# A change to a kernel

A Trainium2 kernel in raw Bass. Each change is traced through the code before it is run; then its result is given, and at the end why.

## The inputs

From the reference program:

~~~python
kernel_name = 'mk_gps_d2_gnn_r32_300b6e'
~~~

The reference program's inputs, by name, type and shape:

~~~text
x: float32 [3125, 256]
src: int32 [53125]
dst: int32 [53125]
edge_weight: float32 [53125]
L0_gnn_W: float32 [256, 256]
L0_gnn_b: float32 [256]
L0_mix_w_qkv: float32 [1536, 256]
L0_mix_w_out: float32 [256, 512]
L0_mix_b_out: float32 [256]
L0_ffn_Wr: float32 [256, 8]
L0_ffn_br: float32 [8]
L0_ffn_W1: float32 [8, 256, 512]
L0_ffn_b1: float32 [8, 512]
L0_ffn_W2: float32 [8, 512, 256]
L0_ffn_b2: float32 [8, 256]
L0_ffn_gamma: float32 [256]
L0_ffn_beta: float32 [256]
L1_gnn_W1a: float32 [256, 512]
L1_gnn_b1a: float32 [512]
L1_gnn_W1b: float32 [512, 512]
L1_gnn_b1b: float32 [512]
L1_gnn_W2a: float32 [512, 512]
L1_gnn_b2a: float32 [512]
L1_gnn_W2b: float32 [512, 256]
L1_gnn_b2b: float32 [256]
L1_gnn_eps1: float32 []
L1_gnn_eps2: float32 []
L1_mix_t: float32 [4]
L1_mix_w_qkv: float32 [256, 384]
L1_mix_mem_kv: float32 [2, 4, 32, 4]
L1_mix_w_out: float32 [128, 256]
L1_mix_b_out: float32 [256]
L1_mix_g_out: float32 [256]
L1_mix_g_pre: float32 [256]
L1_ffn_router_w1: float32 [256, 128]
L1_ffn_router_b1: float32 [128]
L1_ffn_router_w2: float32 [128, 6]
L1_ffn_router_b2: float32 [6]
L1_ffn_expert_w1: float32 [6, 256, 256]
L1_ffn_expert_b1: float32 [6, 256]
L1_ffn_expert_w2: float32 [6, 256, 256]
L1_ffn_expert_b2: float32 [6, 256]
L1_ffn_expert_w3: float32 [6, 256, 256]
L1_ffn_expert_b3: float32 [6, 256]
~~~

## The kernel

This version passes the check below. Parts that the changes do not touch are left out, as marked.

~~~python
from contextlib import ExitStack
import concourse.bass as bass
from concourse import mybir
F32 = mybir.dt.float32
F16 = mybir.dt.float16
BF16 = mybir.dt.bfloat16
I32 = mybir.dt.int32
U32 = mybir.dt.uint32
ALU = mybir.AluOpType
ACT = mybir.ActivationFunctionType
AX = mybir.AxisListType.X
P = 128
NODES, D = 3125, 256
EDGES = 53125
T = -(-NODES // P)
# ... lines 16 to 20 left out
ROUNDS = C // U
# ... lines 22 to 46 left out
CELL_RING = 4
# ... lines 48 to 60 left out
        self.eng, self.sem, self.n = eng, sem, 0
# ... lines 62 to 69 left out
def build(nc, a, out):
    with ExitStack() as ctx:
        def sb(name, shape, dt=F32):
            return ctx.enter_context(nc.sbuf_tensor(name, shape, dt))
        def sem(name):
            return ctx.enter_context(nc.semaphore(name))
        X = sb("X", [P, T, D])
        NN = sb("NN", [P, 2 * T * D])
# ... lines 78 to 84 left out
        WA = sb("WA", [P, 5120])
        WB = sb("WB", [P, 3072])
        onehot = sb("onehot", [P, 2 * U, P])
        src_i = sb("src_i", [P, C + U], I32)
        cur = sb("cur", [P, 2 * U], I32)
        rel = sb("rel", [P, C + U])
        wgt = sb("wgt", [P, C + U])
        base_i = sb("base_i", [1, ROUNDS], I32)
        first_base = sb("first_base", [1, ROUNDS], mybir.dt.uint16)
        passes_i = sb("passes_i", [1, 1], I32)
        general_i = sb("general_i", [1, 1], I32)
        slab_base = sb("slab_base", [1, SLABS], I32)
        late_offset = sb("late_offset", [1, 16], I32)
        ident = sb("ident", [P, P])
        ones = sb("ones", [P, P])
        iota_w = sb("iota_w", [P, P])
        small = sb("small", [P, 896])
        bias_b = sb("bias_b", [P, D])
        ps = [ctx.enter_context(nc.psum_tensor(f"ps{i}", [P, 512], F32)) for i in range(8)]
        TA, EDGE, TV, PACC = ps[0:3], ps[3:5], ps[5:7], ps[7]
        stats = small[:, 0:150].rearrange("p (t s) -> p t s", s=6)
        mv = small[:, 150:200].rearrange("p (t s) -> p t s", s=2)
        rstd = small[:, 200:225]
        valid = small[:, 225:250]
        iota_p = small[:, 250:251]
        sc = small[:, 256:640]
        eps_c = small[:, 251:253]
        cols = small[:, 640:896]
        adjacency = nc.dram_tensor("adjacency", (SLABS, P, T, SLABW), BF16, kind="Internal").ap()
        table = [nc.dram_tensor(f"table{i}", (NP, HID if i == 3 else D), F32, kind="Internal").ap()
                 for i in range(4)]
        pa_full, pa_free = sem("pa_full"), sem("pa_free")
        pv_full, pv_free = sem("pv_full"), sem("pv_free")
        dve_step, act_step, pool_step = sem("dve_step"), sem("act_step"), sem("pool_step")
        x_zeroed, x_loaded = sem("x_zeroed"), sem("x_loaded")
        edges_loaded, dst_loaded = sem("edges_loaded"), sem("dst_loaded")
        wa_loaded = [sem("wa0_loaded"), sem("wa1_loaded")]
        wb_loaded = sem("wb_loaded")
        ranges_ready, range_mm, diag_ready = sem("ranges_ready"), sem("range_mm"), sem("diag_ready")
        xn_ready, nt_ready = sem("xn_ready"), sem("nt_ready")
        edge_wait = sem("edge_wait")
        idx_ready = [sem(f"idx_ready{h}") for h in range(4)]
        gathered = [[sem(f"gathered{h}_{k}") for k in range(RING[h + 1] * U // 2)] for h in range(4)]
        onehot_ready = [sem(f"onehot_ready{h}") for h in range(5)]
        product_done = [sem(f"product_done{h}") for h in range(5)]
        added = [sem(f"added{h}") for h in range(5)]
        pass_ready = [sem(f"pass_ready{h}") for h in range(5)]
        table_sbuf = [sem(f"table_sbuf{h}") for h in range(4)]
        table_written = [sem(f"table_written{h}") for h in range(3)]
        row_stored = [sem(f"row_stored{i}") for i in range(4)]
        hidden_hi, hidden_rest, hidden_mid, hidden_lo = sem("hidden_hi"), sem("hidden_rest"), sem("hidden_mid"), sem("hidden_lo")
        chunk_done, hidden_added = sem("chunk_done"), sem("hidden_added")
        at_ready = sem("at_ready")
        out_stored = sem("out_stored")
        stored_ready = sem("stored_ready")
        kv_ready, kv_normed, kv_used = sem("kv_ready"), sem("kv_normed"), sem("kv_used")
        wkv_centred = sem("wkv_centred")
        mix_mm, mix_sb = sem("mix_mm"), sem("mix_sb")
        bias_loaded = sem("bias_loaded")
        route_mm, route_sb = sem("route_mm"), sem("route_sb")
        expert_loaded = sem("expert_loaded")
        w2_scaled, w2b_loaded = sem("w2_scaled"), sem("w2b_loaded")
        w2a_loaded, q_normed, q_in = sem("w2a_loaded"), sem("q_normed"), sem("q_in")
        rn_ready, norm_asked = sem("rn_ready"), sem("norm_asked")
        experts_loaded = [sem("experts0_loaded"), sem("experts1_loaded")]
        experts_gathered = [sem("expert0_gathered"), sem("expert1_gathered")]
        idx0_ready = sem("idx0_ready")
        cols_loaded, b2_loaded = sem("cols_loaded"), sem("b2_loaded")
        w1_loaded, w1_used = sem("w1_loaded"), sem("w1_used")
        qk_ready, stream_ready, w2_gathered = sem("qk_ready"), sem("stream_ready"), sem("w2_gathered")
# ... lines 155 to 160 stand in the diff
        hi_ready, rest_ready, mid_ready, lo_ready = sem("hi_ready"), sem("rest_ready"), sem("mid_ready"), sem("lo_ready")
        piece_loaded = [sem(f"piece_loaded{i}") for i in range(4)]
        piece_used, slab_half, dense_added = sem("piece_used"), sem("slab_half"), sem("dense_added")
        def load(eng, dst, src, s):
            eng.dma_start(dst, src).then_inc(s, 16)
        block = ctx.enter_context(nc.Block())
        wkvT = WA[:, 0:2048].rearrange("p (c n) -> p c n", n=1024)
        wq = WA[:, 2048:3072].rearrange("p (j f) -> p j f", f=D)
        woT = WA[:, 3072:4096].rearrange("p (j f) -> p j f", f=D)
        wgT = WA[:, 4096:4608].rearrange("p (c f) -> p c f", f=D)
        mixM = WA[:, 4608:5120].rearrange("p (c f) -> p c f", f=D)
        w1g = WA[:, 0:2048].rearrange("p (e c f) -> p e c f", c=KC, f=HID)
        w2g = WA[:, 2048:4096].rearrange("p (e c f) -> p e c f", c=HC, f=D)
        hG = AS[:, 0:2 * 8 * GROUP * P].rearrange("p (b c n) -> p b c n", c=8, n=GROUP * P)
        rflat = rows[:, :, :].rearrange("p u d -> p (u d)")
        b2g = rflat[:, 0:512].rearrange("p (e f) -> p e f", f=D)
        gamma_b, beta_b, b2c = AS[:, 10240:10496], AS[:, 10496:10752], rflat[:, 0:256]
        ybar = rflat[:, 0:256].rearrange("p (c m) -> p c m", m=P)
        slab = NN[:, 0:5100].bitcast(BF16).rearrange("p (t n) -> p t n", n=SLABW)
        cells = NN[:, 5100:6100].bitcast(BF16).rearrange("p (b n) -> p b n", n=CELLS)
        sources_in = NN[:, 6100:6356].bitcast(BF16).rearrange("p (b n) -> p b n", n=P)
        iota500 = WB[:, 2310:2560].bitcast(F16)
        pieces = [v.bitcast(BF16).rearrange("p (t n) -> p t n", n=SLABW) for v in (
            onehot[:, 0:8, :].rearrange("p u n -> p (u n)")[:, 0:1020],
            onehot[:, 8:16, :].rearrange("p u n -> p (u n)")[:, 0:1020], WA[:, 1024:2044], WA[:, 2048:3068])]
        hi16 = rflat[:, 896:4096].bitcast(BF16).rearrange("p (t d) -> p t d", d=D)
        both16 = NN[:, 0:T * D].bitcast(BF16).rearrange("p (t s d) -> p t s d", s=2, d=D)
        staged = WA[:, 3072:5120].rearrange("p (b d) -> p b d", d=HID)
        remainder2 = WA[:, 0:1024].rearrange("p (b d) -> p b d", d=HID)
        def hidden16(t):
            home, i = (rflat, t) if t < 5 else (VB, t - 5) if t < 9 else (NN, t - 9)
            return home[:, 768 * i:768 * i + 768].bitcast(BF16).rearrange("p (s d) -> p s d", d=HID)
        remainder = WA[:, 4352:5120].rearrange("p (b d) -> p b d", d=D)
        w1a = WA[:, 0:1024].rearrange("p (c f) -> p c f", f=HID)
        w1b = WA[:, 1024:3072].rearrange("p (c f) -> p c f", f=HID)
        w2a = WA[:, 3072:5120].rearrange("p (c f) -> p c f", f=HID)
        w2b = WA[:, 0:1024].rearrange("p (c f) -> p c f", f=D)
        wqkv = WB[:, 0:768].rearrange("p (c f) -> p c f", f=3 * HD1)
        wout1 = WB[:, 768:1024]
        memk, memv = WB[0:MEM, 1024:1152], WB[0:MEM, 1152:1280]
        gout_b, bout_b, b2b_b = WB[:, 1280:1536], WB[:, 1536:1792], WB[:, 1792:2048]
        rw1 = WB[:, 2048:2304].rearrange("p (c f) -> p c f", f=P)
        rw2 = WB[:, 2304:2304 + E1]
        b3 = WB[0:E1, 2560:2816]
        mixb_b = WB[:, 2816:3072]
        kv1 = AS[:, 2 * WIDE:2 * WIDE + 2 * NP].rearrange("p (s t c) -> p s t c", s=2, c=HD1)
        Y = AS[:, 2 * WIDE:2 * WIDE + T * D].rearrange("p (t d) -> p t d", d=D)
        qT = VB[:, 0:NP]
        W3 = WA[:, 3072:5120]
        junk = W3[:, 0:256]
        kmax, diag1, ctx_bd = W3[:, 256:384], W3[:, 384:512], W3[:, 512:640]
        m2 = W3[:, 640:896]
        rn = cols[:, 128:128 + T]
        junk1 = AS[:, 10752:11008]
        q1 = W3[:, 1024:1280].rearrange("p (b c) -> p b c", b=2)
        we = WA[:, 0:3072].rearrange("p (b l c f) -> p b l c f", b=2, l=3, f=D)
        N3 = AS[:, 0:T * D].rearrange("p (t d) -> p t d", d=D)
        h1 = AS[:, 0:KC * NP].rearrange("p (c n) -> p c n", n=NP)
        h2 = AS[:, KC * NP:2 * KC * NP].rearrange("p (c n) -> p c n", n=NP)
        wT = rflat[0:E1, 0:NP]
        route = [WA[:, 3072 + 150 * i:3222 + 150 * i].rearrange("p (t e) -> p t e", e=E1) for i in range(6)]
        rcol = [WA[:, 4000 + 32 * i:4000 + 32 * i + T] for i in range(8)]
        memkT, gpre = cols[:, 0:4], cols[:, 4:6]
        b1a, b1b, b2a = cols[:, 6:10], cols[:, 10:14], cols[:, 14:18]
        eb1, eb2 = cols[:, 18:30], cols[:, 30:42]
        rb1, rb2 = cols[:, 42:43], cols[:, 43:49]
        wr = cols[:, 49:65].rearrange("p (c e) -> p c e", e=E0)
        br = cols[:, 65:73]
        eps_in = cols[:, 73:75]
        b1g = cols[:, 80:88]
# ... lines 231 to 251 left out
        cell_of, source_in = A2[:, 5632:6048], A2[:, 6048:6464]
# ... lines 253 to 255 left out
        def subs_of(h, r):
            b, i = divmod(r - 2, 12)
            if not 0 <= b < SLABS // 2 or i >= -(-SLAB_SUBS // 3):
                return []
            first = (b + (SLABS // 2 if h == 2 else 0)) * SLAB_SUBS
            return list(range(first + 3 * i, first + min(3 * i + 3, SLAB_SUBS)))
# ... lines 262 to 481 left out
        def degree_sums(dve, st, beside):
            dve.sem_inc(added[0], 2)
            windows = dve.value_load(passes_i[0:1, 0:1], min_val=1, max_val=T)
            def one_hots(chunk, buffer):
                nc.vector.tensor_tensor(
                    onehot16[:, buffer, :, :], iota16.unsqueeze(1).to_broadcast([P, U, P]),
                    rel16[:, bass.ds(chunk, U)].unsqueeze(2).to_broadcast([P, U, P]), ALU.is_equal).then_inc(onehot_ready[0], 1)
# ... lines 489 to 520 left out
        def add_pass(dve, st, h, side=None, mid=None, general=False):
            nch = hop_width(h)
            ahead = RING[h] * U
            def one_hots(row, buffer, r=None):
                for k in range(U):
# ... lines 526 to 528 left out
                    nc.vector.tensor_scalar(onehot[:, buffer * U + k, :], iota_w[:, :], rel[:, bass.ds(c, 1)], wgt[:, bass.ds(c, 1)],
                                            ALU.is_equal, ALU.mult).then_inc(onehot_ready[h], 1)
            def sources(row, half):
                nc.vector.tensor_copy(cur[:, half * U:(half + 1) * U], src_i[:, bass.ds(row * U, U)]).then_inc(idx_ready[h - 1], 1)
# ... lines 533 to 586 left out
        def _(pool):
# ... lines 588 to 590 left out
            st.add(nc.gpsimd.memset(ones[:, :], 1.0))
            st.do(nc.gpsimd.memset(valid, 1.0))
            st.add(nc.gpsimd.affine_select(out=ident[:, :], in_=ident[:, :], compare_op=ALU.is_equal, fill=0.0,
# ... lines 594 to 625 left out
            for t in range(T):
                pool.wait_ge(rest_ready, t + 1)
                nc.gpsimd.tensor_copy(both16[:, t, 0, :], remainder[:, t % 3, :]).then_inc(mid_ready, 1)
            gather_general(pool, 3)
            for t in range(T):
                pool.wait_ge(hidden_rest, t + 1)
                nc.gpsimd.tensor_copy(hidden16(t)[:, 1, :], remainder2[:, t % 2, :]).then_inc(hidden_mid, 1)
            gather_general(pool, 4)
        @block.tensor
        def _(pe):
            A = Bank(pe, TA, pa_free, True)
            V = Bank(pe, TV, pv_free, True)
            pe.wait_ge(pool_step, 7)
            pe.wait_ge(diag_ready, 1)
            nc.tensor.matmul(PACC[:, 0:ROUNDS], ones[0:ROUNDS, :], sc[0:ROUNDS, 0:ROUNDS],
                             start=True, stop=True).then_inc(range_mm, 1)
            pe.wait_ge(diag_ready, 2)
            nc.tensor.transpose(V.next()[0:1, 0:ROUNDS], sc[0:ROUNDS, 82:83], ident[0:ROUNDS, 0:ROUNDS]).then_inc(pv_full, 1)
            def normalised_transposed(first, g, src=N):
                for t in group(g):
                    pe.wait_ge(xn_ready, first * T + t + 1)
                    o = A.next()
                    for c in range(KC):
                        mm = nc.tensor.transpose(o[:, c * P:(c + 1) * P], src[:, t, c * P:(c + 1) * P], ident[:, :])
                    mm.then_inc(pa_full, 1)
            degree_products(pe)
            pe.wait_ge(degree_ready, 1)
            for t in range(T):
                mm = nc.tensor.transpose(PACC[:, t * PARTS:(t + 1) * PARTS], VB[0:PARTS, t * P:(t + 1) * P], ident[0:PARTS, 0:PARTS])
            mm.then_inc(degree_mm, 1)
            pe.wait_ge(degree_ready, 2)
            for q in range(0, T, 4):
                o = A.next()
                for t in range(q, min(q + 4, T)):
                    mm = nc.tensor.transpose(o[:, (t - q) * P:(t - q + 1) * P], dnode[:, t:t + 1].to_broadcast([P, P]), ident[:, :])
                mm.then_inc(pa_full, 1)
            for g in range(GROUPS):
                normalised_transposed(0, g)
            kv_bank = [None]
            def keys_and_values(t, half, c):
                if t == 0:
                    pe.wait_ge(wkv_centred, 1)
                    pe.wait_ge(nt_ready, T)
                if c == 0:
                    kv_bank[0] = A.next()
                mm = nc.tensor.matmul(kv_bank[0][:, :], NT[:, c, t * P:(t + 1) * P], wkvT[:, c, half * 512:(half + 1) * 512],
                                      start=(c == 0), stop=(c == KC - 1))
                if c == KC - 1:
                    mm.then_inc(pa_full, 1)
            def head_products(t, first):
                if first == 0:
                    pe.wait_ge(kv_normed, t + 1)
                for j in range(first, first + 2):
                    mm = nc.tensor.matmul(PACC[:, j * P:(j + 1) * P], kv[:, t % 2, 512 + j * P:512 + (j + 1) * P],
                                          kv[:, t % 2, j * P:(j + 1) * P], start=(t == 0 and j == 0),
                                          stop=(t == T - 1), skip_group_check=True)
                if first == 2:
                    mm.then_inc(kv_used, 1)
            def sub_bases():
                pe.wait_ge(sub_diag, 1)
                nc.tensor.matmul(TV[0][:, 0:SUBS + 1], ones[0:ROUNDS, :], NN[0:ROUNDS, 0:SUBS + 1], start=True, stop=True).then_inc(sub_mm, 1)
            def broken_anywhere():
                pe.wait_ge(sub_diag, 2)
                nc.tensor.matmul(TV[1][:, 0:1], ones[:, :], broken, start=True, stop=True).then_inc(sub_mm, 1)
            def build_tile(h, s, j):
                if j == 0:
                    if s == 0:
                        pe.wait_ge(cell_zero, 1)
                    if s == SUBS // 2:
                        pe.wait_ge(pa_free, A.n)
# ... lines 696 to 702 stand in the diff
                def at(r, k):
                    def both():
                        if (r, k) in side:
                            side[r, k]()
                        if k >= 2 and (k - 2) // 2 < len(subs_of(h, r)):
                            build_tile(h, subs_of(h, r)[(k - 2) // 2], k % 2)
                    return both
                return {(r, k): at(r, k) for r in range(ROUNDS) for k in range(U)}
            beside_hop1 = {}
            for t in range(T):
                for half in range(2):
                    for c in range(KC):
                        beside_hop1[2 * t + half, 1 + 4 * c] = lambda t=t, half=half, c=c: keys_and_values(t, half, c)
                    beside_hop1[2 * t + 3, 3 + 4 * half] = lambda t=t, half=half: head_products(t, 2 * half)
            assert max(beside_hop1)[0] < ROUNDS
            def heads_by_output():
                pe.wait_ge(mix_sb, 1)
                for j in range(4):
                    o = A.next()
                    nc.tensor.matmul(o[:, 0:D], bdT[:, j, :], woT[:, j, :], start=True, stop=True).then_inc(pa_full, 1)
            def queries_by_heads():
                pe.wait_ge(mix_sb, 5)
                for c in range(KC):
                    o = A.next()
                    for j in range(4):
                        mm = nc.tensor.matmul(o[:, 0:D], wq[:, j, c * P:(c + 1) * P], pj[:, j, :], start=(j == 0), stop=(j == 3))
                    mm.then_inc(pa_full, 1)
            beside_hop1[1, 0] = sub_bases
            beside_hop1[2, 0] = broken_anywhere
            product_pass(pe, 1, with_build(1, beside_hop1))
            pe.wait_ge(slab_added, SUBS // 2)
            for t in range(T):
                if t % GROUP == 0:
                    pe.wait_ge(slice_ready, t // GROUP + 1)
                o = A.next()
                for c in range(KC):
                    mm = nc.tensor.transpose(o[:, c * P:(c + 1) * P], AT[:, c, t * P:(t + 1) * P], ident[:, :])
                mm.then_inc(pa_full, 1)
            def attention_product(t):
                if t == 0:
                    pe.wait_ge(mix_sb, 6)
                o = V.next()
                for c in range(KC):
                    mm = nc.tensor.matmul(o[:, 0:D], NT[:, c, t * P:(t + 1) * P], mixM[:, c, :], start=(c == 0), stop=(c == KC - 1))
                mm.then_inc(pv_full, 1)
            beside_hop2 = {(2 * t + 2, 3): lambda t=t: attention_product(t) for t in range(T)}
            beside_hop2[0, 1], beside_hop2[0, 5] = heads_by_output, queries_by_heads
            product_pass(pe, 2, with_build(2, beside_hop2))
            pe.wait_ge(slab_added, SUBS)
            def hops_out(t):
                if t % GROUP == 0:
                    pe.wait_ge(relu_ready, t // GROUP + 1)
                o = V.next()
                for c in range(KC):
                    mm = nc.tensor.matmul(o[:, 0:D], AT[:, c, t * P:(t + 1) * P], wgT[:, c, :], start=(c == 0), stop=(c == KC - 1))
                mm.then_inc(pv_full, 1)
            for s in range(GROUPS + 2):
                if s < GROUPS:
                    for t in group(s):
                        hops_out(t)
                if s >= 2:
                    normalised_transposed(1, s - 2)
                    for t in group(s - 2):
                        for c in range(KC):
                            mm = nc.tensor.matmul(PACC[:, c:c + 1], N[:, t, c * P:(c + 1) * P], valid[:, t:t + 1],
                                                  start=(t == 0 and c == 0), stop=(t == T - 1), skip_group_check=True)
            mm.then_inc(route_mm, 1)
            pe.wait_ge(route_sb, 1)
            pe.wait_ge(cols_loaded, 16)
# ... lines 772 to 776 left out
            for g in range(GROUPS + 1):
                if g < GROUPS:
                    for c in range(8):
                        if g == 0 and c % 4 == 0:
                            pe.wait_ge(experts_gathered[c // 4], 16 * (KC + 1))
                        for half in range(2):
                            o = A.next()
                            n0 = g * GN + half * HALF
# ... lines 785 to 821 left out
            def spread_maxima():
                pe.wait_ge(qk_ready, 2)
                nc.tensor.matmul(V.next()[:, 0:P], ones[:, :], diag1, start=True, stop=True).then_inc(pv_full, 1)
# ... lines 825 to 831 left out
            def key_sums():
                for t in range(T):
                    m = P if t < T - 1 else LAST
                    nc.tensor.matmul(PACC[:, P:P + 1], kv1[0:m, 0, t, :], ones[0:m, 0:1], start=(t == 0), stop=False)
                nc.tensor.matmul(PACC[:, P:P + 1], memk, ones[0:MEM, 0:1], start=False, stop=True).then_inc(mix_mm, 1)
# ... lines 837 to 857 left out
            def dense_products():
                for i in range(PIECES):
                    b, q = divmod(i, GROUPS)
# ... lines 861 to 911 left out
            def hidden_products():
# ... lines 913 to 916 left out
                for i in range(PIECES):
                    b, q = divmod(i, GROUPS)
# ... lines 919 to 941 left out
            wide(w2a, AT, HC, None)
            pe.wait_ge(pa_free, A.n)
            pe.wait_ge(w2b_loaded, 16)
            def hidden_out(t):
                o = V.next()
                for c in range(HC):
                    mm = nc.tensor.matmul(o[:, 0:D], HT[:, c, t * P:(t + 1) * P], w2b[:, c, :], start=(c == 0), stop=(c == HC - 1))
                mm.then_inc(pv_full, 1)
            for t in range(T):
                hidden_out(t)
            assert V.n == V_GNN1
            for g in range(GROUPS):
                normalised_transposed(3, g, N3)
            pe.wait_ge(nt_ready, 4 * T)
            ends = wide(rw1, NT, KC, None)
            for t in range(T):
                pe.wait_ge(pa_free, ends[((t + 1) * P - 1) // SL])
                mm = nc.tensor.matmul(PACC[:, t * E1:(t + 1) * E1], VB[:, t * P:(t + 1) * P], rw2, start=True, stop=True)
            mm.then_inc(route_mm, 1)
            for e in range(E1):
                w = we[:, e % 2]
                pe.wait_ge(experts_loaded[e % 2], 16 * (e // 2 + 1))
                ends = wide(w[:, 0], NT, KC, None)
                ends = wide(w[:, 1], h1, KC, ends)
                if e == 0:
                    pe.wait_ge(route_sb, 2)
                    for q in range(0, T, 4):
                        o = A.next()
                        for t in range(q, min(q + 4, T)):
                            mm = nc.tensor.transpose(o[0:E1, (t - q) * P:(t - q + 1) * P], route[5][:, t, :], ident[:, :])
                        mm.then_inc(pa_full, 1)
                    pe.wait_ge(pa_free, A.n)
                    for t in range(T):
                        nc.tensor.matmul(V.next()[:, 0:D], wT[:, t * P:(t + 1) * P], b3, start=True, stop=True).then_inc(pv_full, 1)
                    assert V.n == V_B3
                for t in range(T):
                    pe.wait_ge(pa_free, ends[((t + 1) * P - 1) // SL])
                    o = V.next()
                    for k in range(KC):
                        mm = nc.tensor.matmul(o[:, 0:D], h2[:, k, t * P:(t + 1) * P], w[:, 2, k, :], start=(k == 0), stop=(k == KC - 1))
                    mm.then_inc(pv_full, 1)
        @block.scalar
        def _(act):
            A = Bank(act, TA, pa_full, False)
            st = Steps(act, act_step)
            roots = [0]
            def root(v):
                roots[0] += 1
                act.wait_ge(asked, roots[0])
                nc.scalar.activation(v, v, ACT.Sqrt).then_inc(answered, 1)
            def exp(v):
                roots[0] += 1
                act.wait_ge(asked, roots[0])
                nc.scalar.activation(v, v, ACT.Exp).then_inc(answered, 1)
            def transposed_copies(tiles):
                for t in tiles:
                    o = A.next()
                    nc.scalar.copy(NT[:, :, t * P:(t + 1) * P], o[:, 0:D].rearrange("p (c n) -> p c n", n=P)).then_inc(pa_free, 1)
                    act.wait_ge(pa_free, A.n)
                    act.sem_inc(nt_ready, 1)
            root(dnode[:, 0:T])
            root(rstd)
            act.wait_ge(degree_ready, 2)
            for t in range(A_ROWS):
                act.wait_ge(xn_ready, t + 1)
                nc.scalar.activation(R[:, t, :], N[:, t, :], ACT.Identity, scale=dnode[:, t:t + 1]).then_inc(table_sbuf[0], 1)
            for q in range(0, T, 4):
                n = (min(q + 4, T) - q) * P
                o = A.next()
# ... lines 1011 to 1026 stand in the diff
                o = A.next()
                nc.scalar.activation(N[:, t, :], o[:, 0:D], ACT.Identity, scale=dnode[:, 2 * T + t:2 * T + t + 1]).then_inc(pa_free, 1)
                act.wait_ge(pa_free, A.n)
                act.sem_inc(table_sbuf[1], 1)
            for j in range(4):
                o = A.next()
                nc.scalar.mul(pj[:, j, :], o[:, 0:D], 1.0 / NODES).then_inc(pa_free, 1)
            act.wait_ge(pa_free, A.n)
            act.sem_inc(mix_sb, 4)
            for c in range(KC):
                o = A.next()
# ... lines 1038 to 1043 stand in the diff
                    part = AT[:, 0:KC, s * GN:(s + 1) * GN]
                    nc.scalar.activation(part, part, ACT.Relu).then_inc(relu_ready, 1)
                if 1 <= s <= GROUPS:
                    root(rstd[:, (s - 1) * GROUP:s * GROUP])
                if s >= 2:
                    transposed_copies(group(s - 2))
            exp(sc[:, 0:8])
            exp(sc[:, 0:8])
            exp(sc[:, 40:41])
            def leading_part(g):
                act.wait_ge(xn_ready, 2 * T + (g + 1) * GROUP)
                nc.scalar.copy(hi16[:, g * GROUP:(g + 1) * GROUP, :], N[:, g * GROUP:(g + 1) * GROUP, :]).then_inc(hi_ready, 1)
            for g in range(GROUPS + 3):
                for c in range(8 if g < GROUPS else 0):
                    if g == 0 and c % 4 == 0:
                        act.wait_ge(experts_gathered[c // 4], 16 * (KC + 1))
                    for half in range(2):
                        o = A.next()
                        n = min(HALF, NODES - g * GN - half * HALF)
                        nc.scalar.activation(hG[:, g % 2, c, half * HALF:half * HALF + n], o[:, 0:n], ACT.Gelu,
                                             bias=b1g[:, c:c + 1]).then_inc(pa_free, 1)
                for n in (g - 3, g - 2):
                    if 0 <= n < GROUPS:
                        root(rstd[:, n * GROUP:(n + 1) * GROUP])
                if g >= 4:
                    transposed_copies(group(g - 4))
                    leading_part(g - 4)
            transposed_copies(group(GROUPS - 1))
            leading_part(GROUPS - 1)
            def squares(src, tiles, dump):
                for t in tiles:
                    st.settle()
                    st.add(nc.scalar.activation(dump, src[:, t, :], ACT.Square, accum_out=rn[:, t:t + 1]))
            def norms():
                st.settle()
                nc.scalar.activation(rn, rn, ACT.Sqrt).then_inc(norm_asked, 1)
            for g in range(GROUPS):
                squares(N, group(g), junk1)
            norms()
            act.wait_ge(rn_ready, 1)
            for t in range(T + 1):
                if t < T:
                    o = A.next()
                    nc.scalar.activation(q1[:, t % 2, :], o[:, 0:HD1], ACT.Identity, scale=rn[:, t:t + 1]).then_inc(q_in, 1)
                    nc.scalar.activation(kv1[:, :, t, :], o[:, HD1:3 * HD1].rearrange("p (s c) -> p s c", c=HD1), ACT.Identity,
                                         scale=rn[:, t:t + 1]).then_inc(pa_free, 1)
                if t >= 1:
                    o = A.next()
                    nc.scalar.copy(qT[:, (t - 1) * P:t * P], o[:, 0:P]).then_inc(pa_free, 1)
                if t < T:
                    exp(q1[:, t % 2, :])
            exp(kv1[:, 0, :, :].rearrange("p t c -> p (t c)"))
            exp(memk)
            act.wait_ge(pv_free, V_MIX1)
            squares(Y, range(T), junk)
            norms()
            def wide(dst, bias, chunks, then=None):
                for s in range(SLICES):
                    for c in range(chunks):
                        o = A.next()
                        n = slice_of(s)
                        nc.scalar.activation(dst[:, c, n], o[:, 0:n.stop - n.start], ACT.Relu,
                                             bias=bias[:, c:c + 1]).then_inc(pa_free, 1)
                    if then:
                        then(s)
            def hidden_rows(tiles):
                for t in tiles:
                    if t >= 4:
                        act.wait_ge(row_stored[t % 4], 16 * (t // 4))
                        act.wait_ge(hidden_rest, t - 3)
# ... lines 1114 to 1125 left out
            for g in range(GROUPS):
                root(rstd[:, g * GROUP:(g + 1) * GROUP])
# ... lines 1128 to 1142 left out
        def _(dve):
# ... lines 1144 to 1254 left out
            def head_products_out():
                st.do(nc.vector.memset(bdT, 0.0))
                dve.wait_ge(kv_used, T)
                for half in range(2):
                    s = slice(half * DH0, (half + 1) * DH0)
# ... lines 1260 to 1290 left out
                x = X[:, g * GROUP:(g + 1) * GROUP, :]
                st.do(nc.vector.tensor_tensor(x, x, bias_b[:, :].unsqueeze(1).to_broadcast([P, GROUP, D]), ALU.add))
            beside_hop1 = {2 * t + 1: lambda t=t: normalise_kv(t) for t in range(T)}
            for g in range(GROUPS):
                beside_hop1[2 * g + 2] = lambda g=g: add_bias(g)
            scratch = NN[:, 0:T * D]
            sub_rel, src_block = scratch[:, 512:928], scratch[:, 1024:1440].bitcast(I32)
            src_low = scratch[:, 1536:1952].bitcast(I32)
            sub_at, sub_far = scratch[0:1, 2048:2048 + SUBS], scratch[0:1, 2304:2304 + SUBS]
            slab_at, row_base = scratch[0:1, 2560:2560 + SLABS], scratch[0:1, 2624:2624 + ROUNDS]
            def spread_subs():
                dve.wait_ge(table_written[0], 16 * TABLE_DMAS[0])
                dve.wait_ge(table_sbuf[0], A_ROWS)
                st.do(nc.vector.tensor_tensor(wide4, high4[:, 0:1], low4[:, 0:1], ALU.subtract))
                for q in range(1, 4):
                    st.do(nc.vector.tensor_tensor(high4[:, q:q + 1], high4[:, q:q + 1], low4[:, q:q + 1], ALU.subtract))
                    st.do(nc.vector.tensor_tensor(wide4, wide4, high4[:, q:q + 1], ALU.max))
                st.do(nc.vector.tensor_scalar(low4, low4, low, None, ALU.subtract))
                st.add(nc.vector.tensor_scalar(scratch[0:ROUNDS, SUBS:SUBS + 1], wide4, float(SUBW - 1), None, ALU.is_gt))
                st.add(nc.vector.tensor_tensor(scratch[0:ROUNDS, 0:SUBS].rearrange("p (r q) -> p r q", q=4),
                                               ident[0:ROUNDS, 0:ROUNDS].unsqueeze(2).to_broadcast([ROUNDS, ROUNDS, 4]),
                                               low4.unsqueeze(1).to_broadcast([ROUNDS, ROUNDS, 4]), ALU.mult))
                st.add(nc.vector.tensor_scalar(src_block, src_i[:, 0:C], -P, None, ALU.bitwise_and))
                st.add(nc.vector.tensor_scalar(src_low, src_i[:, 0:C], P - 1, None, ALU.bitwise_and))
                for n in range(4):
                    w = min(P, CELLS - n * P)
                    st.add(nc.vector.tensor_scalar(iota500[:, n * P:n * P + w], iota_w[:, 0:w], float(n * P), None, ALU.add))
                st.add(nc.vector.tensor_copy(row_base, first_base[:, :]))
                st.settle()
                st.do(nc.vector.tensor_copy(source_in, src_low))
                dve.sem_inc(sub_diag, 1)
            def cell_numbers():
                dve.wait_ge(sub_mm, 1)
                spread = TV[0][:, 0:SUBS]
                st.add(nc.vector.tensor_tensor(sub_at.rearrange("p (r q) -> p r q", q=4), spread[0:1, :].rearrange("p (r q) -> p r q", q=4),
                                               row_base.unsqueeze(2).to_broadcast([1, ROUNDS, 4]), ALU.add))
                st.do(nc.vector.tensor_tensor(sub_rel.rearrange("p (s j) -> p s j", j=2), rel[:, 0:C].rearrange("p (s j) -> p s j", j=2),
                                              spread.unsqueeze(2).to_broadcast([P, SUBS, 2]), ALU.subtract))
                st.add(nc.vector.tensor_copy(cell_of, src_block))
                firsts = sub_at.rearrange("p (b i) -> p b i", i=SLAB_SUBS)
                st.do(nc.vector.tensor_scalar(slab_at, firsts[:, :, 0], float(WIDE - SLABW), None, ALU.min))
                st.add(nc.vector.tensor_copy(slab_base[:, :], slab_at))
                st.add(nc.vector.tensor_tensor(firsts, firsts, slab_at.unsqueeze(2).to_broadcast([1, SLABS, SLAB_SUBS]), ALU.subtract))
                st.do(nc.vector.scalar_tensor_tensor(out=cell_of, in0=cell_of, scalar=SUBW / P, in1=sub_rel, op0=ALU.mult, op1=ALU.add))
                real, last = scratch[:, 2700:2701], cell_of[:, C - 1:C]
                st.do(nc.vector.tensor_scalar(real, iota_p, float(EDGES - (C - 1) * P), None, ALU.is_lt))
                st.do(nc.vector.tensor_tensor(last, last, real, ALU.mult))
                st.do(nc.vector.tensor_scalar(real, real, 1.0, None, ALU.subtract))
                st.do(nc.vector.tensor_tensor(last, last, real, ALU.add))
                st.do(nc.vector.tensor_scalar(sub_far, sub_at, 0.0, float(SLABW - SUBW), ALU.max, ALU.min))
                st.add(nc.vector.tensor_copy(sub_offset, sub_far[:, 0:192]))
                st.do(nc.vector.tensor_copy(late_offset[:, :], sub_far[:, 192:SUBS]))
                st.do(nc.vector.tensor_tensor(sub_far, sub_far, sub_at, ALU.subtract))
                st.do(nc.vector.tensor_tensor(sub_far, sub_far, sub_far, ALU.mult))
                st.do(nc.vector.tensor_reduce(scratch[0:1, 2701:2702], sub_far, AX, ALU.add))
                st.do(nc.vector.tensor_scalar(broken, indeg, 256.0, None, ALU.is_gt))
                st.do(nc.vector.tensor_tensor(broken, broken, TV[0][:, SUBS:SUBS + 1], ALU.add))
                st.do(nc.vector.tensor_tensor(broken[0:1, :], broken[0:1, :], scratch[0:1, 2701:2702], ALU.add))
                dve.sem_inc(sub_diag, 1)
            def choose_path():
                dve.wait_ge(sub_mm, 2)
                st.do(nc.vector.tensor_scalar(dense_ok, TV[1][:, 0:1], 0.0, None, ALU.is_le))
                st.do(nc.vector.tensor_copy(scratch[0:1, 2702:2703], passes_i[:, :]))
                st.do(nc.vector.tensor_scalar(scratch[0:1, 2703:2704], TV[1][0:1, 0:1], 0.0, None, ALU.is_gt))
                st.do(nc.vector.tensor_tensor(scratch[0:1, 2702:2703], scratch[0:1, 2702:2703], scratch[0:1, 2703:2704], ALU.mult))
                nc.vector.tensor_scalar(general_i[:, :], scratch[0:1, 2702:2703], 1.0, None, ALU.add).then_inc(ranges_ready, 1)
                dve.wait_ge(ranges_ready, 3)
            def cells_of(s):
                for n in (2 * s, 2 * s + 1):
# ... lines 1360 to 1367 stand in the diff
                dve.wait_ge(built, 2 * s + 2)
                if s:
                    dve.wait_ge(slab_added, s)
                part = slab[:, :, bass.ds(p, SUBW)]
                nc.vector.tensor_tensor(part, part, build_bank(s)[:, 0:CELLS].rearrange("p (t n) -> p t n", n=SUBW),
                                        ALU.add).then_inc(slab_added, 1)
            def begin(s):
                if s % SLAB_SUBS == 0:
                    b = s // SLAB_SUBS
                    if b == SLABS // 2:
                        dve.wait_ge(table_written[1], 16 * TABLE_DMAS[1])
                    if b:
                        dve.wait_ge(slab_stored, 16 * b)
                    nc.vector.memset(NN[:, 0:5100], 0.0).then_inc(cell_zero, 1)
                    dve.wait_ge(cell_zero, b + 1)
                cells_of(s)
            def building(h):
                def mid(r):
                    subs = subs_of(h, r)
                    for s in subs[0:1]:
                        add_cells(s)
                    for s in subs[2:]:
                        begin(s)
                return mid
            def build_round(h, r):
                for s in subs_of(h, r)[1:]:
                    add_cells(s)
                for s in subs_of(h, r + 1)[0:2]:
                    begin(s)
            def with_build(h, side):
                return {r: lambda r=r: [build_round(h, r), side.get(r, lambda: None)()] if r > 1 else [side.get(r, lambda: None)(), build_round(h, r)] for r in range(ROUNDS)}
            beside_hop1[0] = lambda: [spread_subs(), cell_numbers()]
            first_kv = beside_hop1[1]
            beside_hop1[1] = lambda: [first_kv(), choose_path()]
            add_pass(dve, st, 1, with_build(1, beside_hop1), mid=building(1))
            for s in range(GROUPS):
                close_hop(s)
            for s in range(GROUPS):
                at = part_of(AT[:, 0:KC, :], s)
                dve.wait_ge(pa_full, A_HOP1 + (s + 1) * GROUP)
                st.add(nc.vector.scalar_tensor_tensor(out=at, in0=at, scalar=0.5, in1=dinv_of(s), op0=ALU.mult, op1=ALU.mult))
            st.settle()
            def accumulate(dst, tiles=range(T)):
                for t in tiles:
                    o = V.next()
                    nc.vector.tensor_tensor(dst[:, t, :], dst[:, t, :], o[:, 0:D], ALU.add).then_inc(pv_free, 1)
                dve.wait_ge(pv_free, V.n)
            head_products_out()
            add_pass(dve, st, 2, with_build(2, {2 * t + 2: lambda t=t: accumulate(X, [t]) for t in range(T)}), mid=building(2))
            dve.wait_ge(slab_stored, 16 * SLABS)
            def softmax(v, part, stat):
                wide_stat = stat.unsqueeze(2).to_broadcast(list(part.shape))
                st.do(nc.vector.tensor_reduce(stat, part, AX, ALU.max))
                nc.vector.tensor_tensor(part, part, wide_stat, ALU.subtract).then_inc(asked, 1)
                answer()
                st.do(nc.vector.tensor_reduce(stat, part, AX, ALU.add))
                st.do(nc.vector.reciprocal(stat, stat))
                st.do(nc.vector.tensor_tensor(part, part, wide_stat, ALU.mult))
            def answer():
                roots[0] += 1
                dve.wait_ge(answered, roots[0])
            for s in range(GROUPS + 2):
                if s < GROUPS:
                    close_hop(s)
                if 1 <= s <= GROUPS:
                    accumulate(X, group(s - 1))
                    stats_of(X, s - 1)
                if s >= 2:
                    normalised(X, s - 2, xn_ready)
# ... lines 1437 to 1696 left out
            def first_hit(prob, best, mask):
# ... lines 1698 to 1702 left out
                st.do(nc.vector.tensor_tensor(mask, hit, each(c3), ALU.is_equal))
# ... lines 1704 to 1776 left out
~~~

## The check

Each version is built for the chip and then run in the instruction-level simulator with its race detector on. The run must end, and the outputs must be finite and agree with the reference within bounds. A version can fail by a data race, a semaphore race, a deadlock, NaN or inf, wrong values, a read of memory that it has not written, or a refusal by the build. The simulator fills memory that was never written with NaN and refuses most reads of bytes that still belong to an earlier tile.

## Change 1, to the kernel above

~~~diff
--- before.py
+++ after.py
@@ -155,6 +155,7 @@
         degree_ready, degree_mm, rows_scaled = sem("degree_ready"), sem("degree_mm"), sem("rows_scaled")
         slice_ready, relu_ready = sem("slice_ready"), sem("relu_ready")
         asked, answered = sem("asked"), sem("answered")
+        sources_ready, source_step = sem("sources_ready"), sem("source_step")
         sub_diag, sub_mm = sem("sub_diag"), sem("sub_mm")
         cells_ready, built, slab_added, slab_stored = sem("cells_ready"), sem("built"), sem("slab_added"), sem("slab_stored")
         cell_zero = sem("cell_zero")
@@ -696,7 +697,8 @@
                     if s >= 2:
                         pe.wait_ge(slab_added, s - 1)
                 n = 2 * s + j
-                pe.wait_ge(cells_ready, 2 * n + 2)
+                pe.wait_ge(cells_ready, n + 1)
+                pe.wait_ge(sources_ready, n + 1)
                 nc.tensor.matmul(build_bank(s)[:, 0:CELLS], sources_in[:, n % CELL_RING, :], cells[:, n % CELL_RING, :],
                                  start=(j == 0), stop=(j == 1)).then_inc(built, 1)
             def with_build(h, side):
@@ -1011,16 +1013,31 @@
                 nc.scalar.copy(VB[:, q * P:q * P + n], o[:, 0:n]).then_inc(pa_free, 1)
             transposed_copies(range(T))
             act.wait_ge(table_written[0], 16 * TABLE_DMAS[0])
-            for t in range(T):
+            def sources_of(subs):
+                for s in subs:
+                    if s == 0:
+                        act.wait_ge(cell_zero, 1)
+                    for n in (2 * s, 2 * s + 1):
+                        if n >= CELL_RING:
+                            act.wait_ge(built, n - CELL_RING + 1)
+                        hot = sources_in[:, n % CELL_RING, :]
+                        nc.scalar.activation(hot, iota500[:, 0:P], ACT.Abs, scale=-1.0, bias=source_in[:, n:n + 1]).then_inc(source_step, 1)
+                        act.wait_ge(source_step, n + 1)
+                        nc.scalar.activation(hot, hot, ACT.Relu, scale=-1.0, bias=ones[:, 0:1]).then_inc(sources_ready, 1)
+            for r in range(ROUNDS):
+                t, half = divmod(r, 2)
                 b = t % 2
-                if t >= 2:
-                    act.wait_ge(kv_used, t - 1)
-                for half in range(2):
+                sources_of(subs_of(1, r)[2:])
+                if t < T:
+                    if t >= 2 and half == 0:
+                        act.wait_ge(kv_used, t - 1)
                     o = A.next()
                     part = slice(half * 512, (half + 1) * 512)
                     nc.scalar.copy(kv[:, b, part], o[:, :]).then_inc(kv_ready, 1)
                     nc.scalar.activation(kvsq[:, b, part], o[:, :], ACT.Square).then_inc(pa_free, 1)
-                root(sc[:, 256 + 32 * b:256 + 32 * b + 16])
+                sources_of(subs_of(1, r + 1)[0:2])
+                if t < T and half == 1:
+                    root(sc[:, 256 + 32 * b:256 + 32 * b + 16])
             act.wait_ge(degree_ready, 3)
             act.wait_ge(slab_stored, 16 * (SLABS // 2))
             for t in range(T):
@@ -1038,6 +1055,8 @@
                 nc.scalar.copy(mixM[:, c, :], o[:, 0:D]).then_inc(pa_free, 1)
             act.wait_ge(pa_free, A.n)
             act.sem_inc(mix_sb, 1)
+            for r in range(ROUNDS):
+                sources_of(subs_of(2, r))
             for s in range(GROUPS + 2):
                 if s < GROUPS:
                     act.wait_ge(slice_ready, GROUPS + s + 1)
@@ -1360,8 +1379,6 @@
                     if n >= CELL_RING:
                         dve.wait_ge(built, n - CELL_RING + 1)
                     nc.vector.tensor_scalar(cells[:, n % CELL_RING, :], iota500, cell_of[:, n:n + 1], None, ALU.is_equal).then_inc(cells_ready, 1)
-                    nc.vector.tensor_scalar(sources_in[:, n % CELL_RING, :], iota500[:, 0:P], source_in[:, n:n + 1], None,
-                                            ALU.is_equal).then_inc(cells_ready, 1)
             def add_cells(s):
                 offset = sub_offset[0:1, s:s + 1] if s < 192 else late_offset[0:1, s - 192:s - 191]
                 p = dve.value_load(offset, min_val=0, max_val=SLABW - SUBW)
~~~

### Trace

1. The diff, hunk by hunk.
- Hunk 1 adds semaphores `sources_ready` and `source_step`.
- Hunk 2 (PE `build_tile`) replaces `cells_ready >= 2n+2` with `cells_ready >= n+1` and `sources_ready >= n+1`.
- Hunk 3 (ACT, hop 1) adds `sources_of`, which writes `sources_in` (NN columns 6100:6356, bf16, ring of 4) from `iota500`, `source_in` and `ones`. It also turns the `t` loop into a loop over `r`, with sources before and after each kv copy and `root` placed last.
- Hunk 4 (ACT, hop 2) adds `sources_of(subs_of(2, r))` after the `mix_sb` increment.
- Hunk 5 (DVE `cells_of`) drops the sources one-hot and its `cells_ready` increment.

2. Constants. `C` is ceil(53125/128) = 416 and `onehot16[:, buffer, :, :]` is [P, U, P]. The views `p (r q)` with q=4 and `j=2` give SUBS = C/2 = 208, so ROUNDS = 52 and U = 8. `late_offset` has 16 entries, matching 208-192. SLABW is 5100*2/25 = 408. `subs_of` starts slabs at rounds 2, 14, 26 and 38 if SLABS//2 is 4, with SLAB_SUBS 26. Then `subs_of(1,2)` = [0,1,2], `subs_of(1,3)` = [3,4,5] and `subs_of(1,10)` = [24,25].

3. Values. The first activation gives |source - iota|, integers 0 to 127, exact in bf16. The second gives Relu(1 - that), which is 1 at equality and 0 elsewhere. That is the removed `is_equal` result. Scale is an immediate and bias is a [P,1] operand, both of which the Trainium skill's page on ScalarE allows, and its page says cheap functions such as relu and abs are in every set.

4. Same-engine order on ACT. The second activation reads `hot` right after the first writes it. Each trip increments `source_step` once, and `act.wait_ge(source_step, n + 1)` stands between them. For n = 0 it waits 1; for n = 415 it waits 416. This requires every n in order and exactly once. Hop 1 takes [0,1] at r=1, [2] at r=2, [3,4] still at r=2 and [5] at r=3. The last slab round holds two subs, so the slice `[2:]` is empty. Order holds.

5. Ring reuse. Trip n = 4 waits `built >= 1`, so matmul 0 has finished with slot 0. Trip n = 5 waits 2. PE now needs both `cells_ready >= n+1` and `sources_ready >= n+1`, and DVE gives one `cells_ready` increment per n. The counts agree.

6. Who writes the operands before the first read? `iota500` is written under `st.add` and settled, then `source_in` under `st.do`, both in `spread_subs`. The first `memset(NN[:, 0:5100])` that increments `cell_zero` comes later on DVE, and ACT waits `cell_zero >= 1` at s == 0. The bytes are therefore ordered. The price of that wait is the next question.

7. Where does DVE raise `cell_zero` the first time? `begin(0)` is called from `build_round(1, 1)`, through `for s in subs_of(h, r + 1)[0:2]`. The `mid` route starts only `subs[2:]`, so it cannot raise it earlier. `with_build` picks the order by `if r > 1`. For r = 1 it takes the other arm: `[side.get(r, ...)(), build_round(h, r)]`. So at round 1 DVE runs `beside_hop1[1]`, which is `[first_kv(), choose_path()]`, and only then `begin(0)`.

8. What does `first_kv` need? It is `normalise_kv(0)`. Its body is left out. ACT's counterpart is `root(sc[:, 256 + 32 * b:...])`, which does `act.wait_ge(asked, roots[0])`, takes the Sqrt in place and increments `answered`. There is one root per t and one `normalise_kv` call per t. The keys can be normalised, and `kv_normed` raised, only from the square root. With no separate completing call in `beside_hop1`, the request and the wait on `answered` belong inside that single call.

9. ACT by hand:
- r = 0: `sources_of([])`, kv copy half 0, `sources_of(subs_of(1,1)[0:2])` = nothing, no root because half = 0.
- r = 1: `sources_of([])`, kv copy half 1, then `sources_of([0, 1])`. Here s == 0, so ACT stops at `act.wait_ge(cell_zero, 1)`. The root for t = 0 stands after this line.

DVE at the same point: `normalise_kv(0)` has both kv halves, sends `asked`, and waits for `answered`. ACT cannot reach the Sqrt until `cell_zero` is 1, and DVE cannot reach the memset until the Sqrt is answered. ACT's instructions are in program order, and the wait is ahead of the root. No other engine increments `cell_zero` or `answered` in the printed lines. The cycle closes on two engines.

10. Does the same order harm later rounds? At r = 3, DVE runs `build_round(1, 3)` first and `normalise_kv(1)` after it. ACT runs `sources_of(subs_of(1,4)[0:2])` and then root. The two orders match, and so they do for every odd r > 1. Only round 1 is inverted. In the old code ACT had no wait on `cell_zero`, so the inverted arm was harmless.

11. Hop 2. `sources_of` starts at s = 104, n = 208, and its wait `built >= 205` is already met, with no `table_written[1]` wait on ACT. Could it overwrite N rows that a table store still reads? N appears to share NN's first half, its definition being left out. ACT reaches this point only after consuming `queries_by_heads`, issued by PE at (0, 5). That follows earlier hop-2 products, which need rows gathered from the finished table. The order is transitive, so this does not look like a race, though `product_pass` is not printed.

12. End of life. Later overwriters of `source_in` and `sources_in` follow `slab_added`, hence `built`, hence `sources_ready`. Covered.

13. Weighing. The values, ring and counts hold, and hop 2 looks ordered. The circular wait in round 1 of hop 1, between `cell_zero` and `answered`, comes first and does not depend on timing. One unseen piece is the body of `normalise_kv`, whose wait on the root's answer is strongly implied. The run is expected to stop there.

Verdict before the run: it deadlocks (chance of passing: 7 in 100).

### Result

The version deadlocked.

~~~text
DeadlockException: Deadlock detected!
simulate(): machine quiescent with 29 timeline(s) still parked — deadlock:
  core 0 I-17904: parked on SemWait { wait: SyncWait { sync_type: semaphore, id: 240, ant_name: Some("cell_zero"), wait_mode: sem_ge_imm, wait_value: Some(1), wait_reg: None }, receive_overhead_ns: 8 }
  core 0 I-22952: parked on SemWait { wait: SyncWait { sync_type: semaphore, id: 231, ant_name: Some("answered"), wait_mode: sem_ge_imm, wait_value: Some(3), wait_reg: None }, receive_overhead_ns: 7 }
[cut]
~~~

## Trying a fix

Step 9 found this fault. I-17904 is ACT's wait `cell_zero >= 1` at `s == 0`. I-22952 is DVE's wait `answered >= 3`: after the roots of `dnode` and `rstd`, the third is t = 0's. The root must be answered before `sources_of([0, 1])`.

~~~diff
--- before.py
+++ after.py
@@ -1036,7 +1036,7 @@
                     nc.scalar.copy(kv[:, b, part], o[:, :]).then_inc(kv_ready, 1)
                     nc.scalar.activation(kvsq[:, b, part], o[:, :], ACT.Square).then_inc(pa_free, 1)
-                sources_of(subs_of(1, r + 1)[0:2])
                 if t < T and half == 1:
                     root(sc[:, 256 + 32 * b:256 + 32 * b + 16])
+                sources_of(subs_of(1, r + 1)[0:2])
             act.wait_ge(degree_ready, 3)
             act.wait_ge(slab_stored, 16 * (SLABS // 2))
~~~

At r = 1 ACT now answers first, so DVE can reach `begin(0)`. At odd r > 1 DVE runs `build_round` before its request, but that needs only sources of round r, which ACT has already issued; at r = 3 these end at s = 5. Sequence and counts of `source_step` and `sources_ready` stay the same. What remains is a fault that the deadlock hid, most likely in hop 2, where ACT writes `sources_in` without a direct wait on `table_written[1]`. Chance of passing: 84 in 100.

The patched version passed the check.

The pass confirms that answering the root first breaks the cycle; the body of `normalise_kv` stayed unseen, and the patched version was not run on a chip. "I-17904 is ACT's wait" is not shown: the message names no engine, and PE's `pe.wait_ge(cell_zero, 1)` fits too. The patch cures the fault. At odd r > 1 it also places new sources behind the root, which the fault does not call for; by step 10, swapping only at r = 1 would do (not run).

## Why change 1 failed

The rule comes from the code: each engine passes its waits in program order, so an answer must not stand behind a wait whose increment the asking engine makes only after that answer. Before the change no printed wait on ACT ahead of the third root depended on the slab's first memset, so that root could be reached; later roots did depend on it, through PE's `pe.wait_ge(cell_zero, 1)` in round 2, but by then DVE has its third answer. A chip would hang too (not run); the Trainium skill's page on debugging hangs names unsatisfiable semaphore waits as a cause.

The trace in hindsight. The forecast of a deadlock was right. Steps 7 and 9 decided it, and both hold. Step 8 rested on the left-out body of `normalise_kv`; the parked wait for the third answer supports its reading. Step 11 rested on unprinted lines of `product_pass` and on the home of N; the patched version keeps that hop-2 code, so the simulator objected to nothing there, which is no proof for a chip. Step 12 also leans partly on left-out lines.

To carry over. When work with a new semaphore wait is placed ahead of an existing answer on one engine, check every round on the other engine, special-cased ones such as the first included: the increment waited for must not come after its wait for that answer.
